# A change to a kernel

A Trainium2 kernel in raw Bass. Each change is traced through the code before it is run; then its result is given, and at the end why.

## The inputs

From the reference program:

~~~python
kernel_name = 'mk_adj_ffn_d2_adj_r2_ed9d74'
~~~

The reference program's inputs, by name, type and shape:

~~~text
x: float32 [16, 512, 128]
adj: float32 [16, 512, 512]
L0_gnn_W: float32 [128, 128]
L0_gnn_b: float32 [128]
L0_ffn_weight: float32 [128, 128]
L0_ffn_bias: float32 [128]
L1_gnn_w_se: float32 [3, 128]
L1_gnn_b_se: float32 [3]
L1_gnn_conv1_w: float32 [128, 128, 1]
L1_gnn_bn1_g: float32 [128]
L1_gnn_bn1_b: float32 [128]
L1_gnn_bn1_m: float32 [128]
L1_gnn_bn1_v: float32 [128]
L1_gnn_conv2_w: float32 [128, 128, 17]
L1_gnn_bn2_g: float32 [128]
L1_gnn_bn2_b: float32 [128]
L1_gnn_bn2_m: float32 [128]
L1_gnn_bn2_v: float32 [128]
L1_gnn_w_msg: float32 [128, 128]
L1_gnn_b_msg: float32 [128]
L1_gnn_w_ih: float32 [384, 256]
L1_gnn_b_ih: float32 [384]
L1_gnn_w_hh: float32 [384, 128]
L1_gnn_b_hh: float32 [384]
L1_ffn_ln_w: float32 [128]
L1_ffn_ln_b: float32 [128]
L1_ffn_W: float32 [128, 128]
L1_ffn_b: float32 [128]
~~~

## The kernel

This version passes the check below. Parts that the changes do not touch are left out, as marked.

~~~python
from contextlib import ExitStack
import concourse.bass as bass
from concourse import mybir
F32 = mybir.dt.float32
BF16 = mybir.dt.bfloat16
F32R = mybir.dt.float32r
ALU = mybir.AluOpType
ACT = mybir.ActivationFunctionType
AX_X = mybir.AxisListType.X
P = 128
B, N, C = 16, 512, 128
NT = N // P
TAPS = 17
HALO = TAPS // 2
EPS = 1e-5
ITERS = 30
STEP = 0.01
GT = 8
GROUPS = B * NT // GT
GN = GT * P
NSE = 3
QUAD = 32
KD = 3 * QUAD + 3 * NSE
KB = 2 * QUAD + 1
LAG_S = 2
LAG_V = 3
LAG_P = 4
LAG_A = 5
LAG_T = 7
ACT_TILES = 1
def wait(eng, sem, count):
    if not isinstance(count, int) or count > 0:
        eng.wait_ge(sem, count)
def settle(eng, passed):
    eng.sem_inc(passed, 1)
def tiles(ap):
    return ap.rearrange("p (t c) -> p t c", c=C)
def spread(col, n, width):
    return col.rearrange("p (t o) -> p t o", o=1).broadcast_to([P, n, width])
def build(nc, x, adj, w0, b0, wf, bf, w_se, b_se, conv1_w, bn1, conv2_w, bn2, w_msg, b_msg,
          w_ih, b_ih, w_hh, b_hh, ln_w, ln_b, w1, b1, out):
    with ExitStack() as ctx:
        def sb(name, shape, dt=F32):
            return ctx.enter_context(nc.sbuf_tensor(name, shape, dt))
        def sem(name):
            return ctx.enter_context(nc.semaphore(name))
        x_tok = sb("x_tok", [P, B * NT, C])
        y_all = sb("y_all", [P, B * NT, C])
        w1_t = sb("w1_t", [P, C])
# ... lines 50 to 54 left out
        def sba(name, shape, dt=F32):
            return phase_a.enter_context(nc.sbuf_tensor(name, shape, dt))
        def split(name, shape):
            return sba(name + "_h", shape, F32R), sba(name + "_l", shape, F32R)
        work = sba("work", [P, 20 * N])
        def piece(first, count):
            return work[:, first * N:(first + count) * N]
        adj_in = [piece(4 * p, 4).rearrange("p (t m) -> p t m", m=N) for p in range(2)]
        adj_t = [piece(8 + 4 * p, 4).rearrange("p (t n) -> p t n", n=N) for p in range(2)]
        edge = piece(16, 4).rearrange("p (t n) -> p t n", n=N)
        conv2_nat = work[:, 0:C * TAPS].rearrange("p (i k) -> p i k", k=TAPS)
        nat = tiles(piece(16, 4))
        spare = piece(8, 4)
        emb_row = spare[0:1, 0:8 * P].rearrange("o (j q i) -> o j q i", j=8, q=4)
        part_f = tiles(spare[0:KB, 8 * P:8 * P + 3 * C])
        lnw_row, lnb_row, tmp_w = (spare[:, 8 * P + (3 + j) * C:8 * P + (4 + j) * C] for j in range(3))
        b1_cols = spare[:, 8 * P + 6 * C:8 * P + 6 * C + KB]
        wt = split("wt", [P, 15 + TAPS, C])
        CONV2, W0, WF, W1 = 0, TAPS, TAPS + 1, TAPS + 2
        IH, HH, MSG, CONV1, WSE = TAPS + 3, TAPS + 9, TAPS + 12, TAPS + 13, TAPS + 14
        wse = split("wse", [P, 4, QUAD])
        part_bf = sba("part_bf", [KB, 3, C], BF16)
        bcol = sba("bcol", [P, 32])
        bmsg_row = sba("bmsg_row", [P, C])
        emb_vec = sba("emb_vec", [KD, 8])
        ln_stat = sba("ln_stat", [P, 4, NT, 6])
        ln_mv = sba("ln_mv", [P, 4, NT, 2])
        ln_ve = sba("ln_ve", [P, 4, NT])
        ln_rs = sba("ln_rs", [P, 4, NT])
        xh = sba("xh", [P, NT, C])
        xh_t = split("xh_t", [P, N])
        xc = [sba(f"xc{p}", [P, N]) for p in range(2)]
        xc_s = split("xc_s", [P, N])
        deg = sba("deg", [P, NT])
        deg0 = sba("deg0", [P, 3, NT])
        dinv = sba("dinv", [P, NT])
        t_tok = sba("t_tok", [P, NT, C])
        agg_tok = sba("agg_tok", [P, NT, C])
        h_full = sba("h_full", [P, N])
        h_pad = split("h_pad", [P, N + 2 * HALO])
        emb_m = sba("emb_m", [KD, N], F32R)
        emb_n = sba("emb_n", [KD, N], F32R)
# ... lines 97 to 118 left out
        psum = ctx.enter_context(nc.psum_tensor("psum", [P, 8, N], F32))
        bank = [psum[:, i, :] for i in range(8)]
        TURN_A, TURN_B, TURN_X, TOK, CONV, CHAN, DIST_A, DIST_B = range(8)
# ... lines 122 to 133 left out
        s_ready = sem("s_ready")
        s_in = [sem(f"s_in{p}") for p in range(2)]
        s_adj_turned = sem("s_adj_turned")
        s_adjt_even = sem("s_adjt_even")
        s_adjt_odd = sem("s_adjt_odd")
        s_deg = sem("s_deg")
        s_dinv = sem("s_dinv")
        s_stat = [sem(f"s_stat{w}") for w in range(4)]
        s_mv = [sem(f"s_mv{w}") for w in range(4)]
        s_rs = [sem(f"s_rs{w}") for w in range(4)]
        s_norm = [sem(f"s_norm{w}") for w in range(4)]
        s_turn = [sem(f"s_turn{w}") for w in range(3)]
        s_xt = [sem(f"s_xt{w}") for w in range(3)]
        s_xl = [sem(f"s_xl{w}") for w in range(3)]
        s_t = sem("s_t")
        s_t_scaled = sem("s_t_scaled")
        s_agg = sem("s_agg")
        s_agg_scaled = sem("s_agg_scaled")
        s_x1 = sem("s_x1")
        s_ffn = sem("s_ffn")
        s_x2 = sem("s_x2")
        s_conv1 = sem("s_conv1")
        s_h1 = sem("s_h1")
# ... lines 157 to 162 left out
        s_msg = sem("s_msg")
# ... lines 164 to 211 left out
        def graph(b):
            return bass.ds(b * NT, NT)
# ... lines 214 to 216 left out
        def col(v):
            return v.rearrange("(p o) -> p o", o=1)
# ... lines 219 to 223 left out
        EMB_BIAS = [(1, 0), (1, 2), (3, 2), (5, 0), (5, 1), (7, 1)]
        EMB_CONST = [(0, 0, 1.0), (0, 2, 1.0), (1, 1, -1.0), (2, 2, 1.0), (3, 0, 1.0), (3, 1, 1.0),
                     (4, 0, 2.0), (4, 1, 1.0), (5, 2, -1.0), (6, 1, 1.0), (7, 0, 1.0), (7, 2, 1.0)]
        NSMALL = len(small) + len(EMB_BIAS) + 3
# ... lines 228 to 231 left out
        NWEIGHTS = len(weights)
        def steps(eng, step):
            step(None, 0, None, 0)
            step(None, 1, 0, 1)
            for b in range(2):
                step(b, b % 2, b + 1, b + 2)
            with eng.Fori(1, B // 2 - 1) as i:
                for p in range(2):
                    step(i * 2 + p, p, i * 2 + (p + 1), i * 2 + (p + 2))
            step(B - 2, 0, B - 1, None)
            step(B - 1, 1, None, None)
            step(B, 0, None, None)
        def slots(eng, slot):
            for k in range(GROUPS):
                slot(0, k)
            with eng.Fori(1, ITERS) as it:
                for k in range(GROUPS):
                    slot(it, k)
            for k in range(GROUPS):
                slot(ITERS, k)
        def loaded(c, q):
            return (c + 2 - q) * 16
        def later(b):
            return b is not None and not (isinstance(b, int) and b == 0)
        def exists(b):
            return b is not None and not (isinstance(b, int) and b == B)
        def earlier(it, k, lag):
            if k >= lag:
                if isinstance(it, int) and it == ITERS:
                    return None
                return it, k - lag, it * GROUPS + (k - lag)
            if isinstance(it, int) and it == 0:
                return None
            return it - 1, k - lag + GROUPS, (it - 1) * GROUPS + (k - lag + GROUPS)
        @block.sync
        def _(sp):
            for dst, src in weights:
                sp.dma_start(dst, src).then_inc(s_wload, 16)
            sp.wait_ge(s_embrow, 1)
            for v, c in small:
# ... lines 272 to 277 left out
            def load(b, p):
                wait(sp, s_adj_turned, 4 * (b - 1))
                settle(sp, s_passed_sp)
                wait(sp, s_deg, 3 * (b - 1))
                settle(sp, s_passed_sp)
                sp.dma_start(adj_in[p], adj_dram[b]).then_inc(s_in[p], 16)
                sp.dma_start(x_tok[:, graph(b), :], x_dram[b]).then_inc(s_in[p], 16)
            sp.wait_ge(s_wturn, 5)
            load(0, 0)
# ... lines 287 to 295 left out
        def _(pool):
# ... lines 297 to 300 left out
            pool.tensor_scalar(bcol[:, T0:T0 + 1], bcol[:, V1:V1 + 1], 1.0, EPS, ALU.mult, ALU.add)
            pool.tensor_scalar(bcol[:, T1:T1 + 1], bcol[:, V2:V2 + 1], 1.0, EPS, ALU.mult, ALU.add).then_inc(s_pow, 1)
            pool.wait_ge(s_pow, 1)
            pool.tensor_tensor(bcol[:, SC1:SC1 + 1], bcol[:, T0:T0 + 1], half_neg[:, 0:1], ALU.pow)
            pool.tensor_tensor(bcol[:, SC2:SC2 + 1], bcol[:, T1:T1 + 1], half_neg[:, 0:1], ALU.pow).then_inc(s_pow, 1)
            def rstd(w, n):
                pool.wait_ge(s_mv[w], n + 1)
                settle(pool, s_passed_pool)
                pool.tensor_scalar(ln_ve[:, w, :], ln_mv[:, w, :, 1], 1.0, EPS, ALU.mult, ALU.add).then_inc(s_rs[w], 1)
                pool.wait_ge(s_rs[w], 2 * n + 1)
                pool.tensor_tensor(ln_rs[:, w, :], ln_ve[:, w, :], half_neg[:, 0:NT], ALU.pow).then_inc(s_rs[w], 1)
            def edges(b, p, mt):
                pool.wait_ge(s_exp, 4 * b + mt + 1)
                pool.tensor_tensor(edge[:, mt, :], edge[:, mt, :], adj_t[p][:, mt, :], ALU.mult).then_inc(s_edge_p, 1)
            def step(b, p, c, d):
# ... lines 316 to 334 left out
                if l1:
                    pool.wait_ge(s_x_conv, 2 * b + 2)
                    wait(pool, s_z_ps, b)
                    pool.tensor_tensor(x_conv[1][:], conv_pre[:], x_conv[0][:].bitcast(F32), ALU.subtract).then_inc(s_x_conv_lo, 1)
                if d is not None:
                    rstd(0, d)
                    pool.wait_ge(s_deg, 3 * d + 3)
                    wait(pool, s_x1, d)
                    pool.tensor_tensor(deg0[:, 2, :], deg0[:, 1, :], half_neg[:, 0:NT], ALU.pow).then_inc(s_dinv, 1)
                    pool.wait_ge(s_dinv, 2 * d + 1)
                    pool.tensor_tensor(dinv[:], deg0[:, 2, :], deg0[:, 0, :], ALU.mult).then_inc(s_dinv, 1)
            steps(pool, step)
            def slot(it, k):
                before = earlier(it, k, LAG_P)
                if before is None:
                    return
                _, j, s = before
                pool.wait_ge(f_v, s + 1)
                wait(pool, f_norm_act, s - 3)
                pool.tensor_tensor(f_rs[:, j % 4, :], f_var[:, j % 2, :], half_neg[:, 0:GT], ALU.pow).then_inc(f_pow, 1)
                pool.wait_ge(f_pow, s + 1)
                wait(pool, f_turn, s - 3)
                t = GT - ACT_TILES
                pool.tensor_tensor(tiles(h_ring[j % 4])[:, 0:t, :], tiles(g_ring[j % 4])[:, 0:t, :],
                                   spread(f_rs[:, j % 4, 0:t], t, C), ALU.mult).then_inc(f_norm, 1)
            slots(pool, slot)
        @block.tensor
        def _(pe):
# ... lines 363 to 376 left out
            pe.wait_ge(s_brow, 1)
            pe.matmul(psum[0:KB, 0, 0:C], b1_cols[:], ident[:], start=True, stop=True).then_inc(s_brow, 1)
            pe.wait_ge(s_embrow, 2)
            for j in range(8):
# ... lines 381 to 384 left out
            def w(j):
                return wt[0][:, j, :], wt[1][:, j, :]
            def product(dst, lhs, rhs, start=True, stop=True):
                pe.matmul(dst, lhs[0], rhs[0], start=start, stop=False)
                pe.matmul(dst, lhs[0], rhs[1], start=False, stop=False)
                return pe.matmul(dst, lhs[1], rhs[0], start=False, stop=stop)
            def cut(parts, first, count):
                return parts[0][:, first:first + count], parts[1][:, first:first + count]
            def turn(k, n):
                pe.wait_ge(s_norm[k], n + 1)
                for t in range(NT):
                    m = pe.transpose(bank[TURN_X][:, P * t:P * t + P], xh[:, t, :], ident[:])
                m.then_inc(s_turn[k], 1)
            def tokens(dst, lhs, rhs, done):
                for t in range(NT):
                    m = product(dst[:, C * t:C * t + C], cut(lhs, P * t, P), rhs)
                m.then_inc(done, 1)
            def adj_turn(d, p, mt):
                if mt >= 2:
                    pe.wait_ge(s_adjt_even if mt == 2 else s_adjt_odd, 2 * d + 1)
                bk = bank[TURN_A if mt % 2 == 0 else TURN_B]
                for t in range(NT):
                    m = pe.transpose(bk[:, P * t:P * t + P], adj_in[p][:, t, P * mt:P * mt + P], ident[:])
                m.then_inc(s_adj_turned, 1)
            def step(b, p, c, d):
                q = 1 - p
                l1 = exists(b)
                l0 = c is not None
                def conv2(first, last):
                    if not l1:
                        return
                    if first == 0:
                        pe.wait_ge(s_h1_lo, b + 1)
                        wait(pe, s_conv_pre, b)
                    for k in range(first, last):
                        m = product(bank[CONV], w(CONV2 + k), cut(h_pad, k, N), start=(k == 0), stop=(k == TAPS - 1))
                    if last == TAPS:
                        m.then_inc(s_conv2, 1)
                def dist(mt):
                    if not l1:
                        return
                    if mt == 0:
                        pe.wait_ge(s_emb_lo, b + 1)
                        wait(pe, s_r, b)
                    if mt == 1:
                        wait(pe, s_z, b)
                    if mt >= 2:
                        pe.wait_ge(s_exp, 4 * b + mt - 1)
                    pe.matmul(bank[DIST_A + mt % 2], emb_m[:, P * mt:P * mt + P], emb_n[:],
                              start=True, stop=True).then_inc(s_dist, 1)
                if l1:
                    pe.wait_ge(s_xt[2], b + 1)
                    pe.wait_ge(s_xl[2], b + 1)
                    wait(pe, s_x_nmp_lo, b)
                    product(bank[CHAN], w(CONV1), cut(xc_s, 0, N)).then_inc(s_conv1, 1)
                    pe.wait_ge(s_x2, b + 1)
                    tokens(bank[TOK], xc_s, w(MSG), s_msg)
                if l0:
                    pe.wait_ge(s_xt[0], c + 1)
                    pe.wait_ge(s_xl[0], c + 1)
                    pe.wait_ge(s_adjt_odd, 2 * c + 2)
                    if b is not None:
                        wait(pe, s_gh_n, b)
                    tokens(bank[TURN_B], xh_t, w(W0), s_t)
                if l1:
                    pe.wait_ge(s_h1, b + 1)
                    product(bank[CHAN][0:KD, :], [x[:].rearrange("p q i -> p (q i)")[:, 0:KD] for x in wse],
                            cut(xc_s, 0, N)).then_inc(s_emb, 1)
                conv2(0, 3)
                if l0:
                    pe.wait_ge(s_t_scaled, c + 1)
                    pe.wait_ge(s_adjt_even, 2 * c + 2)
                    if l1:
# ... lines 458 to 462 left out
                    m.then_inc(s_agg, 1)
                conv2(3, 7)
                if later(b):
                    pe.wait_ge(s_upd, b)
                    if not l1:
                        pe.wait_ge(s_x3, b - 1)
                    for t in range(NT):
                        m = pe.transpose(bank[TURN_X][:, C * t:C * t + C], upd[:, P * t:P * t + P], ident[:])
                    m.then_inc(s_back, 1)
                dist(0)
                dist(1)
                conv2(7, 11)
                if l0:
                    if later(b):
                        pe.wait_ge(s_x3, b)
                    turn(1, c)
                dist(2)
                dist(3)
                conv2(11, 14)
                if l0:
                    pe.wait_ge(s_xt[1], c + 1)
                    pe.wait_ge(s_xl[1], c + 1)
                    pe.wait_ge(s_agg_scaled, c + 1)
                    tokens(bank[TOK], xh_t, w(WF), s_ffn)
                conv2(14, TAPS)
                if d is not None:
                    pe.wait_ge(s_in[p], loaded(d, p))
                    if later(b):
                        pe.wait_ge(s_n_pre, b)
                    adj_turn(d, p, 0)
                    adj_turn(d, p, 1)
                if l1:
                    pe.wait_ge(s_msg_tok, b + 1)
                    for mt in range(NT):
                        if mt % 2 == 0:
                            pe.wait_ge(s_edge_p, 2 * b + mt // 2 + 1)
                        else:
                            pe.wait_ge(s_edge_v, 2 * b + mt // 2 + 1)
                        m = pe.matmul(bank[CHAN], msg_tok[:, mt, :], edge[:, mt, :], start=(mt == 0), stop=(mt == NT - 1))
# ... lines 502 to 505 left out
                if l1:
# ... lines 507 to 512 left out
                    elif not l0:
                        pe.wait_ge(s_gh_n, b)
                    product(bank[TURN_B], w(HH + 2), x_in).then_inc(s_ghn_ps, 1)
                if l0:
                    turn(2, c)
                if l1:
# ... lines 519 to 521 left out
                    product(bank[DIST_A], w(IH), x_c, start=False, stop=False)
                    product(bank[DIST_B], w(IH + 2), x_c, start=False, stop=False)
                    pe.wait_ge(s_x_nmp, b + 1)
                    pe.wait_ge(s_x_nmp_lo, b + 1)
                    product(bank[DIST_A], w(IH + 1), x_n, start=False).then_inc(s_r_ps, 1)
                    if d is not None:
                        pe.wait_ge(s_adjt_even, 2 * d + 2)
                    else:
                        pe.wait_ge(s_n_pre, b)
                    product(bank[TURN_A], w(IH + 4), x_c, stop=False)
                    product(bank[TURN_A], w(IH + 5), x_n, start=False).then_inc(s_gin_ps, 1)
                if d is not None:
                    if l0:
                        pe.wait_ge(s_xl[2], c + 1)
                    turn(0, d)
                if l1:
                    product(bank[DIST_B], w(IH + 3), x_n, start=False).then_inc(s_z_ps, 1)
            steps(pe, step)
            def slot(it, k):
                before = earlier(it, k, LAG_T)
                if before is not None:
                    _, j, s = before
                    pe.wait_ge(f_norm, s + 1)
                    pe.wait_ge(f_norm_act, s + 1)
                    wait(pe, f_state, s - 1)
                    for t in range(GT):
                        m = pe.transpose(g_ps[j % 2][:, t // NT, P * (t % NT):P * (t % NT) + P],
                                         tiles(h_ring[j % 4])[:, t, :], ident[:])
                    m.then_inc(f_turn, 1)
                if not (isinstance(it, int) and it == 0):
                    s = (it - 1) * GROUPS + k
                    pe.wait_ge(f_state, s + 1)
                    if isinstance(it, int) and it == ITERS:
                        if k >= 2:
                            pe.wait_ge(f_out, k - 1)
                        else:
                            pe.wait_ge(f_u, ITERS * GROUPS - 1 + k)
                    else:
                        pe.wait_ge(f_u, s + GROUPS - 1)
                    for h in range(2):
                        pe.matmul(y_ps[k % 2][:, h, :], ones_bf[:], bias1[:].rearrange("p t c -> p (t c)"),
                                  start=True, stop=False, skip_group_check=True)
                        for t in range(NT):
                            m = pe.matmul(y_ps[k % 2][:, h, C * t:C * t + C], y_all[:, GT * k + NT * h + t, :], w1_t[:],
                                          start=False, stop=True, skip_group_check=True)
                    m.then_inc(f_mm, 1)
            slots(pe, slot)
        @block.scalar
        def _(act):
            act.wait_ge(s_ready, 1)
            def vec(c):
                return bcol[:, c:c + 1]
            def adjt_even(c, q, mt):
                act.wait_ge(s_adj_turned, 4 * c + mt + 1)
                wait(act, s_edge_p, 2 * (c - 1))
                wait(act, s_edge_v, 2 * (c - 1))
                act.activation(adj_t[q][:, mt, :], bank[TURN_A], ACT.Copy).then_inc(s_adjt_even, 1)
            def exp(b, mt):
                act.wait_ge(s_dist, 4 * b + mt + 1)
                wait(act, s_nmp, b)
                act.activation(edge[:, mt, :], bank[DIST_A + mt % 2], ACT.Exp).then_inc(s_exp, 1)
            def step(b, p, c, d):
# ... lines 584 to 586 left out
                if l1:
                    act.wait_ge(s_conv1, b + 1)
                    wait(act, s_conv2, b)
                    act.activation(h_full[:], bank[CHAN], ACT.Relu, bias=vec(SH1), scale=vec(SC1))
                    act.activation(h_pad[0][:, HALO:HALO + N], bank[CHAN], ACT.Relu, bias=vec(SH1), scale=vec(SC1)).then_inc(s_h1, 1)
                    act.wait_ge(s_emb, b + 1)
                    wait(act, s_emb_lo, b)
                    for m in range(2):
                        for k in range(2):
                            j = 4 * m + 2 * k
                            ins = act.activation(emb_f[m][k][:], bank[CHAN][0:KD, :], ACT.Identity,
                                                 bias=emb_vec[:, j + 1:j + 2], scale=emb_vec[:, j:j + 1])
                        ins.then_inc(s_emb_sg, 1)
                if later(b):
                    act.wait_ge(s_n_pre, b)
                    wait(act, s_upd, b - 1)
                    act.activation(n_act[:], n_pre[:], ACT.Tanh, bias=vec(BN_)).then_inc(s_n, 1)
                if l1:
                    wait(act, s_dist, 4 * b)
                    for m, emb in enumerate((emb_m, emb_n)):
                        act.wait_ge(s_emb_v, 2 * b + m + 1)
                        act.activation(emb[:], emb_f[m][0][:], ACT.Copy).then_inc(s_emb_hi, 1)
                    for mt in range(NT):
                        exp(b, mt)
                if l0:
                    act.wait_ge(s_turn[1], c + 1)
                    act.wait_ge(s_t, c + 1)
                    act.activation(xh_t[0][:], bank[TURN_X], ACT.Copy, bias=1.0).then_inc(s_xt[1], 1)
                if l1:
                    act.wait_ge(s_conv_pre, b + 1)
                    wait(act, s_z_ps, b)
                    act.activation(x_conv[0][:], conv_pre[:], ACT.Relu, bias=vec(SH2)).then_inc(s_x_conv, 1)
                    act.wait_ge(s_x_conv, 2 * b + 1)
                    act.activation(conv_pre[:], conv_pre[:], ACT.Relu, bias=vec(SH2)).then_inc(s_x_conv, 1)
                if d is not None:
                    adjt_even(d, p, 0)
                if l1:
                    act.wait_ge(s_nmp, b + 1)
                    act.activation(x_nmp[0][:], bank[CHAN], ACT.Copy).then_inc(s_x_nmp, 1)
                if d is not None:
                    adjt_even(d, p, 2)
                if l1:
                    act.wait_ge(s_ghn_ps, b + 1)
                    wait(act, s_rh, b)
                    act.activation(gh_n[:], bank[TURN_B], ACT.Identity, bias=vec(HNB), scale=0.5).then_inc(s_gh_n, 1)
                if l0:
                    act.wait_ge(s_turn[2], c + 1)
                    if later(b):
                        act.wait_ge(s_x_less_n, b)
                    act.activation(xc_s[0][:], bank[TURN_X], ACT.Copy)
                    act.activation(xc[q][:], bank[TURN_X], ACT.Copy).then_inc(s_xt[2], 1)
                if l1:
                    act.wait_ge(s_r_ps, b + 1)
                    act.activation(gate_r[:], bank[DIST_A], ACT.Tanh, bias=vec(RZB), scale=0.5).then_inc(s_r, 1)
                if d is not None:
                    act.wait_ge(s_turn[0], d + 1)
                    wait(act, s_ffn, d)
                    act.activation(xh_t[0][:], bank[TURN_X], ACT.Copy, bias=1.0).then_inc(s_xt[0], 1)
                if l1:
                    act.wait_ge(s_z_ps, b + 1)
                    wait(act, s_z_part, b)
                    act.activation(gate_z[:], bank[DIST_B], ACT.Tanh, bias=vec(ZZB), scale=0.5).then_inc(s_z, 1)
            steps(act, step)
            act.wait_ge(s_norm[3], B)
            def slot(it, k):
                before = earlier(it, k, LAG_S)
                if before is not None:
                    _, j, s = before
                    act.wait_ge(f_u, s + 1)
                    wait(act, f_norm, s - 3)
                    wait(act, f_norm_act, s - 3)
                    act.activation(g_ring[j % 4], u_ring[j % 2], ACT.Silu).then_inc(f_silu, 1)
                before = earlier(it, k, LAG_T)
                if before is not None:
                    _, j, s = before
                    act.wait_ge(f_turn, s + 1)
                    act.activation(y_all[:, GT * j:GT * j + GT, :].rearrange("p t c -> p (t c)"),
                                   g_ps[j % 2].rearrange("p h n -> p (h n)"), ACT.Copy).then_inc(f_state, 1)
                if not (isinstance(it, int) and it == ITERS):
                    if isinstance(it, int) and it == 0:
                        src = y_all[:, GT * k:GT * k + GT, :].rearrange("p t c -> p (t c)")
                    else:
                        act.wait_ge(f_mm, (it - 1) * GROUPS + k + 1)
                        src = y_ps[k % 2].rearrange("p h n -> p (h n)")
                    wait(act, f_u, it * GROUPS + k - 1)
                    act.activation(t_ring[k % 2], src, ACT.Tanh).then_inc(f_tanh, 1)
                before = earlier(it, k, LAG_A)
                if before is not None:
                    _, j, s = before
                    act.wait_ge(f_pow, s + 1)
                    wait(act, f_turn, s - 3)
                    for t in range(GT - ACT_TILES, GT):
                        ins = act.activation(tiles(h_ring[j % 4])[:, t, :], tiles(g_ring[j % 4])[:, t, :], ACT.Copy,
                                             scale=f_rs[:, j % 4, t:t + 1])
                    ins.then_inc(f_norm_act, 1)
            slots(act, slot)
        @block.vector
        def _(dve):
            count = [0]
            def link(ins):
                count[0] += 1
                ins.then_inc(s_fold, 1)
                dve.wait_ge(s_fold, count[0])
            def vec(c):
                return bcol[:, c:c + 1]
# ... lines 692 to 700 left out
            for j, t, value in EMB_CONST:
                ins = dve.memset(emb_row[:, j, :, NSE * t:NSE * t + NSE], value)
            ins.then_inc(s_embrow, 1)
            dve.wait_ge(s_small, 16 * NSMALL)
            dve.wait_ge(s_wload, 16 * NWEIGHTS)
# ... lines 706 to 718 left out
            for r in range(3):
                dve.tensor_copy(b1_cols[:, 32 * r:32 * r + 1], vec(FB1)).then_inc(s_brow if r == 2 else s_fold, 1)
                count[0] += r < 2
            dve.tensor_scalar(emb_row[:, 5, :, 0:NSE], emb_row[:, 5, :, 0:NSE], 2.0, None, ALU.mult).then_inc(s_embrow, 1)
            dve.wait_ge(s_embrow, 2)
            dve.sem_inc(s_folded, 1)
            for g, be, m, sc, sh, t in ((G1, BE1, M1, SC1, SH1, T0), (G2, BE2, M2, SC2, SH2, T1)):
                link(dve.tensor_tensor(vec(sc), vec(sc), vec(g), ALU.mult))
                link(dve.tensor_tensor(vec(t), vec(m), vec(sc), ALU.mult))
                link(dve.tensor_tensor(vec(sh), vec(be), vec(t), ALU.subtract))
            for a, h, dst in ((BR, HR, RZB), (BZ, HZ, ZZB)):
                link(dve.tensor_tensor(vec(T0), vec(a), vec(h), ALU.add))
                link(dve.tensor_scalar(vec(dst), vec(T0), 0.5, None, ALU.mult))
            link(dve.tensor_scalar(vec(HNB), vec(HN), 0.5, None, ALU.mult))
            for j in range(8):
                dve.wait_ge(s_wturn, j + 1)
                n = 4 if j < 7 else 3
                here = [wt[k][:, 4 * j:4 * j + n, :] for k in range(2)]
                link(dve.tensor_copy(here[0], tiles(bank[j])[:, 0:n, :]))
                ins = dve.tensor_tensor(here[1], tiles(bank[j])[:, 0:n, :], here[0].bitcast(F32), ALU.subtract)
                if j < 7:
                    ins.then_inc(s_wcopy, 1)
                if W1 // 4 == j:
                    dve.tensor_copy(w1_t[:], bank[j][:, C * (W1 % 4):C * (W1 % 4) + C])
            se = bank[7][:, 3 * C:3 * C + NSE].rearrange("p (q t i) -> p q t i", q=1, t=1).broadcast_to([P, 4, 3, NSE])
            here = [wse[k][:, :, 0:3 * NSE].rearrange("p q (t i) -> p q t i", i=NSE) for k in range(2)]
            link(dve.tensor_copy(here[0], se))
            dve.tensor_tensor(here[1], se, here[0].bitcast(F32), ALU.subtract).then_inc(s_wcopy, 1)
            dve.wait_ge(s_brow, 2)
            link(dve.tensor_copy(part_f[:, 0, :], psum[0:KB, 0, 0:C]))
            dve.wait_ge(s_embvec, 1)
            dve.tensor_copy(emb_vec[:], psum[0:KD, 1, 0:16].rearrange("p (j o) -> p j o", o=2)[:, :, 0])
            link(dve.tensor_copy(part_bf[:, 0, :], part_f[:, 0, :]))
            link(dve.tensor_tensor(part_f[:, 1, :], part_f[:, 0, :], part_bf[:, 0, :], ALU.subtract))
            link(dve.tensor_copy(part_bf[:, 1, :], part_f[:, 1, :]))
            link(dve.tensor_tensor(part_f[:, 2, :], part_f[:, 1, :], part_bf[:, 1, :], ALU.subtract))
# ... lines 755 to 759 left out
            def x_graph(b):
                return x_tok[:, graph(b), :]
            def stats(w, n):
                settle(dve, s_passed_dve)
                for t in range(NT):
                    ins = dve.bn_stats(ln_stat[:, w, t, :], x_tok[:, bass.ds(n * NT + t, 1), :].rearrange("p t c -> p (t c)"))
                ins.then_inc(s_stat[w], 1)
                dve.wait_ge(s_stat[w], n + 1)
                settle(dve, s_passed_dve)
                for t in range(NT):
                    ins = dve.bn_aggr(ln_mv[:, w, t, :], ln_stat[:, w, t, :])
                ins.then_inc(s_mv[w], 1)
            def norm(w, n):
                dve.wait_ge(s_rs[w], 2 * n + 2)
                if w == 0:
                    wait(dve, s_turn[2], n)
                elif w < 3:
                    dve.wait_ge(s_turn[w - 1], n + 1)
                for t in range(NT):
                    dst = xh[:, t:t + 1, :] if w < 3 else y_all[:, bass.ds(n * NT + t, 1), :]
                    ins = dve.tensor_scalar(dst, x_tok[:, bass.ds(n * NT + t, 1), :], ln_mv[:, w, t, 0:1],
                                            ln_rs[:, w, t:t + 1], ALU.subtract, ALU.mult)
                ins.then_inc(s_norm[w], 1)
            def adjt_odd(c, q, mt):
                dve.wait_ge(s_adj_turned, 4 * c + mt + 1)
                wait(dve, s_edge_p, 2 * (c - 1))
                dve.tensor_copy(adj_t[q][:, mt, :], bank[TURN_B]).then_inc(s_adjt_odd, 1)
            def low(w, n):
                dve.wait_ge(s_xt[w], n + 1)
                dst, high = (xh_t if w < 2 else xc_s)[1], (xh_t if w < 2 else xc_s)[0][:].bitcast(F32)
                if w < 2:
                    ins = dve.scalar_tensor_tensor(out=dst[:], in0=bank[TURN_X], scalar=1.0, in1=high,
                                                   op0=ALU.add, op1=ALU.subtract)
                else:
                    ins = dve.tensor_tensor(dst[:], bank[TURN_X], high, ALU.subtract)
                ins.then_inc(s_xl[w], 1)
            def edges(b, p, mt):
                dve.wait_ge(s_exp, 4 * b + mt + 1)
                dve.tensor_tensor(edge[:, mt, :], edge[:, mt, :], adj_t[p][:, mt, :], ALU.mult).then_inc(s_edge_v, 1)
            def step(b, p, c, d):
                q = 1 - p
                l1 = exists(b)
                l0 = c is not None
                if l1:
                    dve.wait_ge(s_h1, b + 1)
                    wait(dve, s_conv2, b)
                    dve.tensor_tensor(h_pad[1][:, HALO:HALO + N], h_full[:], h_pad[0][:, HALO:HALO + N].bitcast(F32),
                                      ALU.subtract).then_inc(s_h1_lo, 1)
                if l0:
                    dve.wait_ge(s_t, c + 1)
                    dve.wait_ge(s_dinv, 2 * c + 2)
                    wait(dve, s_agg, c)
                    dve.tensor_tensor(t_tok[:], tiles(bank[TURN_B]), spread(dinv[:], NT, C), ALU.mult).then_inc(s_t_scaled, 1)
                if l1:
                    dve.wait_ge(s_msg, b + 1)
                    wait(dve, s_msg_tok, b)
                    dve.tensor_tensor(msg_pre[:], tiles(bank[TOK]),
                                      bmsg_row[:].rearrange("p (o c) -> p o c", o=1).broadcast_to([P, NT, C]),
                                      ALU.add).then_inc(s_msg_pre, 1)
                if later(b):
                    dve.wait_ge(s_r, b)
                    dve.wait_ge(s_gh_n, b)
                    wait(dve, s_n, b - 1)
                    dve.scalar_tensor_tensor(out=n_pre[:], in0=gate_r[:], scalar=1.0, in1=gh_n[:],
                                             op0=ALU.add, op1=ALU.mult).then_inc(s_rh, 1)
                    dve.wait_ge(s_rh, b)
                    dve.wait_ge(s_gin_ps, b)
                    dve.tensor_tensor(n_pre[:], n_pre[:], bank[TURN_A], ALU.add).then_inc(s_n_pre, 1)
                    dve.wait_ge(s_n, b)
                    dve.tensor_tensor(x_less_n[:], xc[q][:], n_act[:], ALU.subtract).then_inc(s_x_less_n, 1)
                    dve.wait_ge(s_x_less_n, b)
                    dve.wait_ge(s_z, b)
                    dve.scalar_tensor_tensor(out=x_less_n[:], in0=gate_z[:], scalar=1.0, in1=x_less_n[:],
                                             op0=ALU.add, op1=ALU.mult).then_inc(s_z_part, 1)
                    dve.wait_ge(s_z_part, b)
                    wait(dve, s_back, b - 1)
                    dve.scalar_tensor_tensor(out=upd[:], in0=x_less_n[:], scalar=0.5, in1=n_act[:],
                                             op0=ALU.mult, op1=ALU.add).then_inc(s_upd, 1)
                if l1:
                    dve.wait_ge(s_emb_hi, 2 * b + 2)
                    for m, emb, first, last in ((0, emb_m, 2, 4), (1, emb_n, 1, 2), (1, emb_n, 3, 4)):
                        rows = slice(QUAD * first, min(QUAD * last, KD))
                        ins = dve.tensor_tensor(emb[rows, :], emb_f[m][0][rows, :], emb[rows, :].bitcast(F32), ALU.subtract)
                    ins.then_inc(s_emb_lo, 1)
                if l0:
                    dve.wait_ge(s_agg, c + 1)
                    dve.tensor_tensor(agg_tok[:], tiles(bank[TOK]), spread(dinv[:], NT, C), ALU.mult).then_inc(s_agg_scaled, 1)
                    dve.wait_ge(s_agg_scaled, c + 1)
                    dve.scalar_tensor_tensor(out=x_graph(c), in0=agg_tok[:], scalar=0.0, in1=x_graph(c),
                                             op0=ALU.max, op1=ALU.add).then_inc(s_x1, 1)
                    dve.wait_ge(s_x1, c + 1)
                    stats(1, c)
                if later(b):
                    dve.wait_ge(s_back, b)
                    dve.tensor_tensor(x_graph(b - 1), x_graph(b - 1), tiles(bank[TURN_X]), ALU.add).then_inc(s_x3, 1)
                if l0:
                    norm(1, c)
                if l1:
                    edges(b, p, 1)
                if later(b):
                    dve.wait_ge(s_x3, b)
                    stats(3, b - 1)
                if l0:
                    low(1, c)
                if l1:
                    edges(b, p, 3)
                if later(b):
                    norm(3, b - 1)
                if l0:
                    dve.wait_ge(s_ffn, c + 1)
                    dve.tensor_tensor(x_graph(c), x_graph(c), tiles(bank[TOK]), ALU.add).then_inc(s_x2, 1)
                    dve.wait_ge(s_x2, c + 1)
                    stats(2, c)
                if l1:
                    dve.wait_ge(s_conv2, b + 1)
                    wait(dve, s_x_conv_lo, b)
                    dve.scalar_tensor_tensor(out=conv_pre[:], in0=bank[CONV], scalar=vec(SC2), in1=xc[p][:],
                                             op0=ALU.mult, op1=ALU.add).then_inc(s_conv_pre, 1)
                if l0:
                    norm(2, c)
                if d is not None:
                    dve.wait_ge(s_in[p], loaded(d, p))
                    stats(0, d)
                    adjt_odd(d, p, 1)
                    wait(dve, s_dinv, 2 * d)
                    dve.tensor_reduce(deg[:], adj_in[p], AX_X, ALU.add).then_inc(s_deg, 1)
                    dve.wait_ge(s_deg, 3 * d + 1)
                    dve.tensor_scalar(deg0[:, 0, :], deg[:], 0.0, None, ALU.not_equal).then_inc(s_deg, 1)
                    dve.scalar_tensor_tensor(out=deg0[:, 1, :], in0=deg[:], scalar=0.0, in1=deg[:],
                                             op0=ALU.is_equal, op1=ALU.add).then_inc(s_deg, 1)
                if l1:
                    dve.wait_ge(s_x_nmp, b + 1)
                    wait(dve, s_z_ps, b)
                    dve.tensor_tensor(x_nmp[1][:], bank[CHAN], x_nmp[0][:].bitcast(F32), ALU.subtract).then_inc(s_x_nmp_lo, 1)
                if d is not None:
                    adjt_odd(d, p, 3)
                if l0:
                    low(2, c)
                if d is not None:
                    norm(0, d)
                    low(0, d)
            steps(dve, step)
            def slot(it, k):
                group = slice(GT * k, GT * k + GT)
                if isinstance(it, int) and it == ITERS:
                    dve.wait_ge(f_mm, (ITERS - 1) * GROUPS + k + 1)
                    dve.tensor_tensor(y_all[:, group, :], x_tok[:, group, :],
                                      y_ps[k % 2].rearrange("p h (t c) -> p (h t) c", c=C), ALU.add).then_inc(f_out, 1)
                else:
                    s = it * GROUPS + k
                    dve.wait_ge(f_tanh, s + 1)
                    wait(dve, f_silu, s - 1)
                    if isinstance(it, int) and it == 0:
                        src = y_all[:, group, :].rearrange("p t c -> p (t c)")
                    else:
                        src = y_ps[k % 2].rearrange("p h n -> p (h n)")
                    dve.scalar_tensor_tensor(out=u_ring[k % 2], in0=t_ring[k % 2], scalar=STEP, in1=src,
                                             op0=ALU.mult, op1=ALU.add).then_inc(f_u, 1)
                now, before = earlier(it, k, LAG_S), earlier(it, k, LAG_V)
                def bn(first, last):
                    if now is None:
                        return
                    _, j, s = now
                    if first == 0:
                        dve.wait_ge(f_silu, s + 1)
                        wait(dve, f_sm, s * 2 - 2)
                    for t in range(first, last):
                        ins = dve.bn_stats(f_stat[:, j % 2, t, :], g_ring[j % 4][:, C * t:C * t + C])
                    if last == GT:
                        ins.then_inc(f_bn, 1)
                bn(0, 2)
                if before is not None:
                    _, j, s = before
                    r = j % 2
                    dve.wait_ge(f_bn, s + 1)
                    dve.tensor_tensor(f_small[:, 0, :], f_stat[:, r, :, 1], f_stat[:, r, :, 4], ALU.subtract)
                    dve.scalar_tensor_tensor(out=f_small[:, 1, :], in0=f_stat[:, r, :, 2], scalar=C * EPS,
                                             in1=f_stat[:, r, :, 5], op0=ALU.add, op1=ALU.add).then_inc(f_sm, 1)
                bn(2, 4)
                if before is not None:
                    dve.wait_ge(f_sm, s * 2 + 1)
                    dve.scalar_tensor_tensor(out=f_small[:, 2, :], in0=f_small[:, 0, :], scalar=C / 4,
                                             in1=f_small[:, 0, :], op0=ALU.mult, op1=ALU.mult).then_inc(f_sm, 1)
                bn(4, 6)
                if before is not None:
                    dve.wait_ge(f_sm, s * 2 + 2)
                    wait(dve, f_pow, s - 1)
                    dve.tensor_tensor(f_var[:, r, :], f_small[:, 1, :], f_small[:, 2, :], ALU.add).then_inc(f_v, 1)
                bn(6, GT)
            slots(dve, slot)
_INS = ['x', 'adj', 'L0_gnn_W', 'L0_gnn_b', 'L0_ffn_weight', 'L0_ffn_bias', 'L1_gnn_w_se', 'L1_gnn_b_se',
# ... lines 951 to 954 left out
def kernel(**inputs):
# ... lines 956 to 961 left out
    for name in _INS:
        a = _np.ascontiguousarray(inputs[name])
        arrays[f"in_{name}_dram"] = a
        aps[name] = nc.dram_tensor(f"in_{name}_dram", a.shape, _mybir.dt.from_np(a.dtype), kind="ExternalInput").ap()
    out = nc.dram_tensor("out_0_dram", inputs['x'].shape, _mybir.dt.float32, kind="ExternalOutput").ap()
# ... lines 967 to 975 left out
~~~

## The check

Each version is built for the chip and then run in the instruction-level simulator with its race detector on. The run must end, and the outputs must be finite and agree with the reference within bounds. A version can fail by a data race, a semaphore race, a deadlock, NaN or inf, wrong values, a read of memory that it has not written, or a refusal by the build. The simulator fills memory that was never written with NaN and refuses most reads of bytes that still belong to an earlier tile.

## Change 1, to the kernel above

~~~diff
--- before.py
+++ after.py
@@ -70,6 +70,7 @@
         lnw_row, lnb_row, tmp_w = (spare[:, 8 * P + (3 + j) * C:8 * P + (4 + j) * C] for j in range(3))
         b1_cols = spare[:, 8 * P + 6 * C:8 * P + 6 * C + KB]
         wt = split("wt", [P, 15 + TAPS, C])
+        w_full = sba("w_full", [P, 3, C])
         CONV2, W0, WF, W1 = 0, TAPS, TAPS + 1, TAPS + 2
         IH, HH, MSG, CONV1, WSE = TAPS + 3, TAPS + 9, TAPS + 12, TAPS + 13, TAPS + 14
         wse = split("wse", [P, 4, QUAD])
@@ -82,7 +83,7 @@
         ln_ve = sba("ln_ve", [P, 4, NT])
         ln_rs = sba("ln_rs", [P, 4, NT])
         xh = sba("xh", [P, NT, C])
-        xh_t = split("xh_t", [P, N])
+        xh_t = sba("xh_t", [P, N])
         xc = [sba(f"xc{p}", [P, N]) for p in range(2)]
         xc_s = split("xc_s", [P, N])
         deg = sba("deg", [P, NT])
@@ -144,7 +145,8 @@
         s_norm = [sem(f"s_norm{w}") for w in range(4)]
         s_turn = [sem(f"s_turn{w}") for w in range(3)]
         s_xt = [sem(f"s_xt{w}") for w in range(3)]
-        s_xl = [sem(f"s_xl{w}") for w in range(3)]
+        s_xl = sem("s_xl")
+        s_xc = sem("s_xc")
         s_t = sem("s_t")
         s_t_scaled = sem("s_t_scaled")
         s_agg = sem("s_agg")
@@ -395,9 +397,9 @@
                 for t in range(NT):
                     m = pe.transpose(bank[TURN_X][:, P * t:P * t + P], xh[:, t, :], ident[:])
                 m.then_inc(s_turn[k], 1)
-            def tokens(dst, lhs, rhs, done):
+            def tokens(dst, lhs, weight, done):
                 for t in range(NT):
-                    m = product(dst[:, C * t:C * t + C], cut(lhs, P * t, P), rhs)
+                    m = pe.matmul(dst[:, C * t:C * t + C], lhs[:, P * t:P * t + P], w_full[:, weight, :], start=True, stop=True)
                 m.then_inc(done, 1)
             def adj_turn(d, p, mt):
                 if mt >= 2:
@@ -434,18 +436,18 @@
                               start=True, stop=True).then_inc(s_dist, 1)
                 if l1:
                     pe.wait_ge(s_xt[2], b + 1)
-                    pe.wait_ge(s_xl[2], b + 1)
+                    pe.wait_ge(s_xl, b + 1)
                     wait(pe, s_x_nmp_lo, b)
                     product(bank[CHAN], w(CONV1), cut(xc_s, 0, N)).then_inc(s_conv1, 1)
+                    pe.wait_ge(s_xc, b + 1)
                     pe.wait_ge(s_x2, b + 1)
-                    tokens(bank[TOK], xc_s, w(MSG), s_msg)
+                    tokens(bank[TOK], xc[p], 2, s_msg)
                 if l0:
                     pe.wait_ge(s_xt[0], c + 1)
-                    pe.wait_ge(s_xl[0], c + 1)
                     pe.wait_ge(s_adjt_odd, 2 * c + 2)
                     if b is not None:
                         wait(pe, s_gh_n, b)
-                    tokens(bank[TURN_B], xh_t, w(W0), s_t)
+                    tokens(bank[TURN_B], xh_t, 0, s_t)
                 if l1:
                     pe.wait_ge(s_h1, b + 1)
                     product(bank[CHAN][0:KD, :], [x[:].rearrange("p q i -> p (q i)")[:, 0:KD] for x in wse],
@@ -471,20 +473,19 @@
                     m.then_inc(s_back, 1)
                 dist(0)
                 dist(1)
-                conv2(7, 11)
+                conv2(7, 12)
                 if l0:
                     if later(b):
                         pe.wait_ge(s_x3, b)
                     turn(1, c)
                 dist(2)
                 dist(3)
-                conv2(11, 14)
+                conv2(12, 15)
                 if l0:
                     pe.wait_ge(s_xt[1], c + 1)
-                    pe.wait_ge(s_xl[1], c + 1)
                     pe.wait_ge(s_agg_scaled, c + 1)
-                    tokens(bank[TOK], xh_t, w(WF), s_ffn)
-                conv2(14, TAPS)
+                    tokens(bank[TOK], xh_t, 1, s_ffn)
+                conv2(15, TAPS)
                 if d is not None:
                     pe.wait_ge(s_in[p], loaded(d, p))
                     if later(b):
@@ -532,7 +533,8 @@
                     product(bank[TURN_A], w(IH + 5), x_n, start=False).then_inc(s_gin_ps, 1)
                 if d is not None:
                     if l0:
-                        pe.wait_ge(s_xl[2], c + 1)
+                        pe.wait_ge(s_xl, c + 1)
+                        pe.wait_ge(s_xc, c + 1)
                     turn(0, d)
                 if l1:
                     product(bank[DIST_B], w(IH + 3), x_n, start=False).then_inc(s_z_ps, 1)
@@ -611,7 +613,7 @@
                 if l0:
                     act.wait_ge(s_turn[1], c + 1)
                     act.wait_ge(s_t, c + 1)
-                    act.activation(xh_t[0][:], bank[TURN_X], ACT.Copy, bias=1.0).then_inc(s_xt[1], 1)
+                    act.activation(xh_t[:], bank[TURN_X], ACT.Copy, bias=1.0).then_inc(s_xt[1], 1)
                 if l1:
                     act.wait_ge(s_conv_pre, b + 1)
                     wait(act, s_z_ps, b)
@@ -633,15 +635,15 @@
                     act.wait_ge(s_turn[2], c + 1)
                     if later(b):
                         act.wait_ge(s_x_less_n, b)
-                    act.activation(xc_s[0][:], bank[TURN_X], ACT.Copy)
-                    act.activation(xc[q][:], bank[TURN_X], ACT.Copy).then_inc(s_xt[2], 1)
+                    act.activation(xc_s[0][:], bank[TURN_X], ACT.Copy).then_inc(s_xt[2], 1)
+                    act.activation(xc[q][:], bank[TURN_X], ACT.Copy).then_inc(s_xc, 1)
                 if l1:
                     act.wait_ge(s_r_ps, b + 1)
                     act.activation(gate_r[:], bank[DIST_A], ACT.Tanh, bias=vec(RZB), scale=0.5).then_inc(s_r, 1)
                 if d is not None:
                     act.wait_ge(s_turn[0], d + 1)
                     wait(act, s_ffn, d)
-                    act.activation(xh_t[0][:], bank[TURN_X], ACT.Copy, bias=1.0).then_inc(s_xt[0], 1)
+                    act.activation(xh_t[:], bank[TURN_X], ACT.Copy, bias=1.0).then_inc(s_xt[0], 1)
                 if l1:
                     act.wait_ge(s_z_ps, b + 1)
                     wait(act, s_z_part, b)
@@ -736,10 +738,11 @@
                 here = [wt[k][:, 4 * j:4 * j + n, :] for k in range(2)]
                 link(dve.tensor_copy(here[0], tiles(bank[j])[:, 0:n, :]))
                 ins = dve.tensor_tensor(here[1], tiles(bank[j])[:, 0:n, :], here[0].bitcast(F32), ALU.subtract)
+                for k, dst in ((W1, w1_t[:]), (W0, w_full[:, 0, :]), (WF, w_full[:, 1, :]), (MSG, w_full[:, 2, :])):
+                    if k // 4 == j:
+                        ins = dve.tensor_copy(dst, bank[j][:, C * (k % 4):C * (k % 4) + C])
                 if j < 7:
                     ins.then_inc(s_wcopy, 1)
-                if W1 // 4 == j:
-                    dve.tensor_copy(w1_t[:], bank[j][:, C * (W1 % 4):C * (W1 % 4) + C])
             se = bank[7][:, 3 * C:3 * C + NSE].rearrange("p (q t i) -> p q t i", q=1, t=1).broadcast_to([P, 4, 3, NSE])
             here = [wse[k][:, :, 0:3 * NSE].rearrange("p q (t i) -> p q t i", i=NSE) for k in range(2)]
             link(dve.tensor_copy(here[0], se))
@@ -784,15 +787,6 @@
                 dve.wait_ge(s_adj_turned, 4 * c + mt + 1)
                 wait(dve, s_edge_p, 2 * (c - 1))
                 dve.tensor_copy(adj_t[q][:, mt, :], bank[TURN_B]).then_inc(s_adjt_odd, 1)
-            def low(w, n):
-                dve.wait_ge(s_xt[w], n + 1)
-                dst, high = (xh_t if w < 2 else xc_s)[1], (xh_t if w < 2 else xc_s)[0][:].bitcast(F32)
-                if w < 2:
-                    ins = dve.scalar_tensor_tensor(out=dst[:], in0=bank[TURN_X], scalar=1.0, in1=high,
-                                                   op0=ALU.add, op1=ALU.subtract)
-                else:
-                    ins = dve.tensor_tensor(dst[:], bank[TURN_X], high, ALU.subtract)
-                ins.then_inc(s_xl[w], 1)
             def edges(b, p, mt):
                 dve.wait_ge(s_exp, 4 * b + mt + 1)
                 dve.tensor_tensor(edge[:, mt, :], edge[:, mt, :], adj_t[p][:, mt, :], ALU.mult).then_inc(s_edge_v, 1)
@@ -800,6 +794,14 @@
                 q = 1 - p
                 l1 = exists(b)
                 l0 = c is not None
+                if d is not None:
+                    dve.wait_ge(s_in[p], loaded(d, p))
+                    wait(dve, s_dinv, 2 * d)
+                    dve.tensor_reduce(deg[:], adj_in[p], AX_X, ALU.add).then_inc(s_deg, 1)
+                    dve.wait_ge(s_deg, 3 * d + 1)
+                    dve.tensor_scalar(deg0[:, 0, :], deg[:], 0.0, None, ALU.not_equal).then_inc(s_deg, 1)
+                    dve.scalar_tensor_tensor(out=deg0[:, 1, :], in0=deg[:], scalar=0.0, in1=deg[:],
+                                             op0=ALU.is_equal, op1=ALU.add).then_inc(s_deg, 1)
                 if l1:
                     dve.wait_ge(s_h1, b + 1)
                     wait(dve, s_conv2, b)
@@ -859,8 +861,6 @@
                 if later(b):
                     dve.wait_ge(s_x3, b)
                     stats(3, b - 1)
-                if l0:
-                    low(1, c)
                 if l1:
                     edges(b, p, 3)
                 if later(b):
@@ -878,15 +878,8 @@
                 if l0:
                     norm(2, c)
                 if d is not None:
-                    dve.wait_ge(s_in[p], loaded(d, p))
                     stats(0, d)
                     adjt_odd(d, p, 1)
-                    wait(dve, s_dinv, 2 * d)
-                    dve.tensor_reduce(deg[:], adj_in[p], AX_X, ALU.add).then_inc(s_deg, 1)
-                    dve.wait_ge(s_deg, 3 * d + 1)
-                    dve.tensor_scalar(deg0[:, 0, :], deg[:], 0.0, None, ALU.not_equal).then_inc(s_deg, 1)
-                    dve.scalar_tensor_tensor(out=deg0[:, 1, :], in0=deg[:], scalar=0.0, in1=deg[:],
-                                             op0=ALU.is_equal, op1=ALU.add).then_inc(s_deg, 1)
                 if l1:
                     dve.wait_ge(s_x_nmp, b + 1)
                     wait(dve, s_z_ps, b)
@@ -894,10 +887,10 @@
                 if d is not None:
                     adjt_odd(d, p, 3)
                 if l0:
-                    low(2, c)
+                    dve.wait_ge(s_xt[2], c + 1)
+                    dve.tensor_tensor(xc_s[1][:], bank[TURN_X], xc_s[0][:].bitcast(F32), ALU.subtract).then_inc(s_xl, 1)
                 if d is not None:
                     norm(0, d)
-                    low(0, d)
             steps(dve, step)
             def slot(it, k):
                 group = slice(GT * k, GT * k + GT)
~~~

### Trace

1. Hunks in order.
- New `w_full` [P,3,C] fp32; `xh_t` becomes one fp32 buffer; `s_xl` becomes one semaphore; `s_xc` is new.
- `tokens`: one fp32 matmul per token tile against `w_full[:, weight, :]`.
- PE: MSG reads `xc[p]` behind `s_xc`; waits on `s_xl[0]`, `s_xl[1]` go; conv2 ranges are 7-12, 12-15, 15-17; `turn(0, d)` waits `s_xl` and `s_xc`.
- ACT: copies into `xh_t`; the `xc_s[0]` copy raises `s_xt[2]`, the `xc[q]` copy raises `s_xc`.
- DVE setup: copies into `w1_t`, `w_full`; `s_wcopy` moves to the last copy.
- DVE: `low` is removed; the degree block moves to the head of the step; `low(2, c)` is inlined.

2. Weights. TAPS=17 gives W0=17, WF=18, W1=19, MSG=29. W0, WF, W1 have k//4=4 and columns 1, 2, 3 of bank 4. MSG has j=7, column 1; for j=7, n=3 covers tiles 28, 29, 30, so column 1 is written. `w_full` indices 0, 1, 2 match the calls `tokens(..., 0, s_t)`, `(..., 1, s_ffn)`, `(..., 2, s_msg)`. At j=4 `s_wcopy` still rises once, now on the `w_full[:, 1, :]` copy. At j=7 the MSG copy carries no increment, but DVE follows with `link(dve.tensor_copy(here[0], se))` and a subtract that raises `s_wcopy`. The Trainium skill, PSUM, states the VectorE queue is strict FIFO. MSG is first read in step b=0 behind `s_xl`, raised by DVE much later. W0 is read in step 1 behind `s_xt[0]`, which descends from DVE's `norm(0, 0)`. The writes precede the reads.

3. Operands. Both matmul inputs are fp32 in SBUF, [128,128] each, output 128 columns of one bank. Four `start=True, stop=True` groups share a bank, and none accumulates. fp32 matmul operands of this form appear as `y_all` against `w1_t`. Space: `w_full` adds 1536 bytes per partition and `xh_t` drops 2048. The net is smaller, and precision is full fp32. Conv taps 0-3, 3-7, 7-12, 12-15, 15-17 cover all 17, with start at k=0 and stop at k=16.

4. Degree block at the head, counts. `loaded(0,0)=32`, `loaded(1,1)=32`, `loaded(2,0)=64`: both DMAs of the slot. Does DVE now wait for a load that needs this same step? `load(d)` waits `s_adj_turned >= 4(d-1)` and `s_deg >= 3(d-1)`. For d=2 that is 4 and 3, which cover graph 0, turned and reduced two steps earlier. For d=15 it is 56 and 42, graph 13. The loop that calls `load` is left out. `wait(dve, s_dinv, 2*d)`: Pool reaches 2d at the end of its step for d-1, after `s_deg >= 3d` and `s_x1 >= d-1`, both raised by DVE in its previous step. No cycle appears. `deg0` is overwritten only after Pool's last read for d-1. `stats(0, d)` reads `x_tok` after the `s_in[p]` wait, which now stands earlier on the same queue.

5. `dinv`. Can the earlier `s_deg` let Pool overwrite `dinv` for d while DVE still uses it for c=d-1? Pool runs `rstd(0, d)` first, waiting `s_mv[0] >= d+1`, raised by `stats(0, d)` late in DVE's step. It also waits `s_x1 >= d`, raised after the `agg_tok` multiply. Both reads of `dinv` are finished by then.

6. Readers of TURN_X after `turn(2, c)`. Before the change ACT ran both copies and raised `s_xt[2]` on the second, so DVE's read started after ACT had left the bank. Now:
- ACT: `act.activation(xc_s[0][:], bank[TURN_X], ACT.Copy).then_inc(s_xt[2], 1)`
- ACT next: `act.activation(xc[q][:], bank[TURN_X], ACT.Copy).then_inc(s_xc, 1)`
- DVE: `dve.wait_ge(s_xt[2], c + 1)`, then `tensor_tensor(xc_s[1][:], bank[TURN_X], ...)`.

Run step (None, 1, c=0, d=1). The first copy raises `s_xt[2]` to 1. ACT starts its second read of bank 2, all 128 partitions. DVE's wait for 1 is met by the same increment, and it reads bank 2, all partitions.

7. Does any DVE wait before that read cover `s_xc`? DVE never waits on `s_xc`. In step c=0 the preceding waits are `s_adj_turned` in `adjt_odd(1, 1, 3)` and `s_turn[1]` in `norm(2, 0)`. PE waits on `s_xc` only later, just before `turn(0, d)`. In steps with l1 the preceding `s_x_nmp >= b+1` is raised by ACT before the copies, not after. Does ACT's second copy wait for DVE? It has no wait at all between the two copies. The two reads are unordered on every trip c=0 to 15. The Trainium skill, PSUM, states that two engines on one bank and quadrant at once collide, a ScalarE read with a VectorE read included, and that colliding readers get wrong data. This is a bank conflict.

8. Next write to TURN_X after those reads. With d present, `turn(0, d)` waits `s_xl` and `s_xc` at c+1, covering all three reads. With d None (c=15), the next write is the `s_back` transposes of b=15. Before them PE waits `s_xl >= 16` and `s_xc >= 16` at the head of that step. The writes are ordered.

9. Removed `low(0, d)` and `low(1, c)`: waits on `s_xt[0]`, `s_xt[1]` leave DVE; TURN_X is then read by ACT alone at those points. After `turn(0, d)`, the next step's PE waits `s_xt[0] >= c+1` before the `s_back` transposes and `turn(1, c)`. After `turn(1, c)`, PE waits `s_xt[1] >= c+1` before `turn(2, c)`. DVE's `x3` read of TURN_X is held apart from `turn(1, c)` by `pe.wait_ge(s_x3, b)`. `xh_t` is rewritten behind `s_t >= c+1` and `s_ffn >= d`, each raised by the last matmul of `tokens`. These close.

10. `xc` readers. MSG reads `xc[p]` for graph b, written as `xc[q]` one step earlier, behind `s_xc >= b+1`. The rewrite for graph b+2 follows `s_turn[2]`, later on PE than those matmuls. DVE reads `xc[p]` for `conv_pre` behind `s_conv2 >= b+1`, which PE raises after its `s_xc` wait. `x_less_n` reads `xc[q]` a step later still. PE lines 507 to 512, which define `x_in`, are left out. `xc_s[1]` is rewritten behind `s_xt[2]`, which follows `s_turn[2]`; the wait set equals that of `low(2, c)`.

11. Weighing. Counts, indices, space and values hold, and no deadlock shows in the printed lines. One fault stands: ACT's copy into `xc[q]` and DVE's subtract into `xc_s[1]` both read bank TURN_X, with nothing ordering them. The gap exists on every trip and is first met at c=0 in the second step. The doubt is whether the detector counts two reads as a conflict; the PSUM rule says the chip does. The forecast is a failure by a PSUM bank conflict.

Verdict before the run: it fails with a data race (chance of passing: 27 in 100).

### Result

The version failed with a data race.

~~~text
PsumBankConflict: PSUM bank conflict (core 0): DVE READ(psum) and the earlier Activation READ(psum) both use PSUM bank 2, partitions 0-31, and nothing orders them: the earlier instruction is Activation instruction #8 and engine DVE is only synchronized with Activation instructions through #7.
Prior Instruction I-2323 : ACT Activation out=[dt.float32@xc0_set:[[512, 128], [1, 512]]] in=[dt.float32@psum_set+1024:[[4096, 128], [1, 512]], 0, 1, 0] func=ActivationFunctionType.Copy  update:S[s_xc]++1
Current Instruction I-3192 : DVE TensorTensor wait:S[s_xt2]>=1 out=[dt.float32r@xc_s_l_set:[[512, 128], [1, 512]]] in=[dt.float32@psum_set+1024:[[4096, 128], [1, 512]], dt.float32@xc_s_h_set:[[512, 128], [1, 512]]] op=AluOpType.subtract  update:S[s_xl]++1
~~~

## Trying a fix

Steps 6 and 7 found it: the ACT read is I-2323, raising `s_xc`; the DVE read is I-3192, waiting `s_xt2` at 1, in bank 2. DVE is synchronized only through ACT #7, and I-2323 is #8. DVE's wait must count `s_xc`.

~~~diff
--- before.py
+++ after.py
@@ -888,5 +888,5 @@
                     adjt_odd(d, p, 3)
                 if l0:
-                    dve.wait_ge(s_xt[2], c + 1)
+                    dve.wait_ge(s_xc, c + 1)
                     dve.tensor_tensor(xc_s[1][:], bank[TURN_X], xc_s[0][:].bitcast(F32), ALU.subtract).then_inc(s_xl, 1)
                 if d is not None:
~~~

`s_xc` rises after ACT's second copy, which follows the `xc_s[0]` copy on the same queue, so one wait covers both the bank and the operand `xc_s[0]`. One increment per graph matches `c + 1`. ACT waits for nothing between its copies, so no new cycle arises. No space is added. What remains is a second fault in the moved degree block, the fp32 weights or the left-out lines; the printed waits show none, so a pass is likely. Chance of passing: 90 in 100.

The patched version passed the check.

The run confirms that the `s_xc` wait orders both ScalarE reads before VectorE's subtract; the patched version was not run on a chip. It cures the fault and gives up the overlap of subtract and second copy. "DVE's wait must count `s_xc`" is too strong: with `s_xt[2]` raised by the later copy, as before the change, the old wait would serve (not run).

## Why change 1 failed

The deciding rule is in the Trainium skill, PSUM — Partial Sum Buffer: two engines on one bank and quadrant at once collide, reads against reads included. Before the change `s_xt[2]` rode on ScalarE's second copy, so `low(2, c)` started after ScalarE had left the bank. A chip would be harmed when the reads overlap: that page reports an error status and mostly wrong data for the readers.

The trace in hindsight. The forecast was right. Steps 6 and 7 decided it, and they hold. The result settles step 11's doubt: the detector counts two unordered reads of one bank by two engines as a conflict.

Step 4's "No cycle appears" rested partly on the left-out loop that calls `load`, and step 10 left `x_in` unseen. Step 3 argued fp32 operand legality from the `y_all` and `w1_t` matmul alone. The patched version keeps the moved degree block and the fp32 `tokens` and passed, so those hold in the simulator. No second fault showed.

To carry over. When a semaphore increment moves among one engine's consecutive reads of a PSUM bank, check that every access another engine makes to the same bank and quadrant once released by it is still ordered after the last of those reads, by that increment or another; two reads collide as well.
